# A change to a kernel

A Trainium2 kernel in raw Bass. Each change is traced through the code before it is run; then its result is given, and at the end why.

## The inputs

From the reference program:

~~~python
kernel_name = 'mk_recurrent_d2_jaxref_r8_718d5f'
~~~

The reference program's inputs, by name, type and shape:

~~~text
L0_attn_hidden_states: float32 [1, 1024, 256]
L0_attn_Wq: float32 [256, 2048]
L0_attn_bq: float32 [2048]
L0_attn_Wc: float32 [256, 1]
L0_attn_bc: float32 [1]
L0_attn_Wk: float32 [256, 128]
L0_attn_bk: float32 [128]
L0_attn_Wv: float32 [256, 128]
L0_attn_bv: float32 [128]
L0_attn_Wlk: float32 [256, 2048]
L0_attn_blk: float32 [2048]
L0_attn_Wlv: float32 [256, 2048]
L0_attn_blv: float32 [2048]
L0_attn_qn_w: float32 [128]
L0_attn_kn_w: float32 [128]
L0_attn_sink_k: float32 [16, 128]
L0_attn_sink_v: float32 [16, 128]
L0_attn_Wo: float32 [2048, 256]
L0_attn_bo: float32 [256]
L0_ffn_router_w: float32 [32, 256]
L0_ffn_gate_w: float32 [32, 96, 256]
L0_ffn_up_w: float32 [32, 96, 256]
L0_ffn_down_w: float32 [32, 256, 96]
L1_attn_Wq: float32 [2048, 256]
L1_attn_bq: float32 [2048]
L1_attn_Wk: float32 [512, 256]
L1_attn_bk: float32 [512]
L1_attn_Wv: float32 [512, 256]
L1_attn_bv: float32 [512]
L1_attn_Wo: float32 [256, 2048]
L1_attn_bo: float32 [256]
L1_attn_key_weights: float32 [32]
L1_ffn_weight: float32 [256, 256]
L1_ffn_lora_A: float32 [8, 16, 256]
L1_ffn_lora_B: float32 [8, 256, 16]
L1_ffn_router_w: float32 [8, 256]
~~~

## The kernel

This version passes the check below. Parts that the changes do not touch are left out, as marked.

~~~python
import numpy as np
import concourse.bass as bass
from concourse import mybir
from contextlib import ExitStack
F32 = mybir.dt.float32
BF16 = mybir.dt.bfloat16
FR = mybir.dt.float32r
I32 = mybir.dt.int32
U16 = mybir.dt.uint16
ALU = mybir.AluOpType
ACT = mybir.ActivationFunctionType
AX = mybir.AxisListType.X
P = 128
S = 1024
T = S // P
# ... lines 16 to 27 left out
G1, HPG, HD1 = 8, 4, 64
# ... lines 29 to 32 left out
def ge(eng, sem, value):
    if not isinstance(value, int) or value > 0:
        eng.wait_ge(sem, value)
class Link:
    def __init__(self, eng, sem, base=0):
        self.eng, self.sem, self.count, self.base = eng, sem, 0, base
# ... lines 39 to 57 left out
def build(nc, din, dout):
    with ExitStack() as ctx:
# ... lines 60 to 62 left out
        def sem(name):
            return ctx.enter_context(nc.semaphore(name))
# ... lines 65 to 105 left out
        PS = ctx.enter_context(nc.psum_tensor("PS", [P, 8, 512], F32))
# ... lines 107 to 111 left out
        def load(sp, dst, src):
            sp.dma_start(dst, src).then_inc(consts, 16)
            loads["n"] = loads.get("n", 0) + 1
        def layer_norm(tag, XN, with_loads):
# ... lines 116 to 120 left out
            with nc.Block() as block:
# ... lines 122 to 149 left out
                def _(dve):
# ... lines 151 to 161 left out
                    for t in range(T):
                        nc.vector.tensor_scalar(XN[:, t, :], X[:, t, :], MV[:, t, 0:1], SC[:, 1, t:t + 1],
                                                ALU.subtract, ALU.mult).then_inc(xn_ready, 1)
# ... lines 165 to 174 left out
                def _(act):
                    for t in range(T):
                        act.wait_ge(turned, t + 1)
                        nc.scalar.activation(XNT[:, :, t * P:(t + 1) * P],
                                             PS[:, t % 4, 0:D].rearrange("p (k n) -> p k n", k=KT),
                                             ACT.Copy).then_inc(copied, 1)
        def route(tag, LG, e0, E, K, compress):
# ... lines 182 to 208 left out
            with nc.Block() as block:
# ... lines 210 to 242 left out
                def _(act):
                    if compress:
                        act.wait_ge(c_max, 1)
                        nc.scalar.activation(MROW[0:1, 0:S], MROW[0:1, 0:S], ACT.Exp).then_inc(c_exp, 1)
# ... lines 247 to 249 left out
                    nc.scalar.activation(WT[0:E, :].rearrange("e (j n) -> e j n", j=2), PS[0:E, 1:3, :],
                                         ACT.Copy).then_inc(w_copied, 1)
# ... lines 252 to 265 left out
                def _(dve):
                    v = nc.vector
                    if compress:
# ... lines 269 to 272 left out
                        row = MROW[0:1, 0:S].rearrange("p (c r) -> p c r", r=RB)
# ... lines 274 to 277 left out
                        v.tensor_tensor(row, row, small.unsqueeze(2).to_broadcast([1, C0, RB]),
                                        ALU.subtract).then_inc(c_max, 1)
# ... lines 280 to 290 left out
                    v.tensor_tensor(buf(6), buf(0), each(T8[:, :, 0]), ALU.subtract).then_inc(shifted, 1)
# ... lines 292 to 294 left out
                    src, dst, step = 3, 4, 1
                    while step < E:
# ... lines 297 to 299 left out
                        src, dst, step = dst, src, 2 * step
# ... lines 301 to 342 left out
        MROW = BIG[:, 0:S + P + C0]
# ... lines 344 to 374 left out
        with nc.Block() as block:
            @block.sync
            def _(sp):
                def step(g, p):
                    ge(sp, h_used, UN * (g - 1))
                    sp.dma_start(WG[:, p], din["gate_t"][:, bass.ds(g * QKV, QKV)]
                                 .rearrange("(k p) n -> p k n", p=P)).then_inc(w_loaded[p], 16)
                    sp.dma_start(WU[:, p], din["up_t"][:, bass.ds(g * QKV, QKV)]
                                 .rearrange("(k p) n -> p k n", p=P)).then_inc(w_loaded[p], 16)
                    sp.dma_start(WD[:, p], din["down_t"][bass.ds(g * QKV, QKV), :]
                                 .rearrange("(c p) n -> p c n", p=P)).then_inc(w_loaded[p], 16)
                    for c, a, b, e in pieces:
                        sp.dma_start(WX[a:b, p, c, :],
                                     wt_dram[bass.ds(g * EG + e, 1), :].to_broadcast([b - a, S])
                                     ).then_inc(w_loaded[p], 16)
# ... lines 390 to 395 left out
            def _(pe):
                def down(v, p, c, n, first):
                    pe.wait_ge(h_ready, v + 1)
                    for j in range(4):
                        t = 4 * n + j
                        ins = nc.tensor.matmul(PS[:, t // 2, (t % 2) * D:(t % 2 + 1) * D],
                                               HU[:, n, j * P:(j + 1) * P], WD[:, p, c, :],
                                               start=(first and t % 2 == 0), stop=False, skip_group_check=True)
                    ins.then_inc(h_used, 1)
                def step(g, p):
                    pe.wait_ge(w_loaded[p], (g - p) * (8 * MOE_LOADS) + 16 * MOE_LOADS)
                    for c in range(CH):
                        for n in range(2):
                            v = g * UN + (2 * c + n)
                            s = (2 * c + n) % 2
                            for bank, w, used, done in ((4, WG, g_used, g_done), (5, WU, h_ready, u_done)):
                                ge(pe, used, v - 1)
                                for k in range(KT):
                                    ins = nc.tensor.matmul(PS[:, bank + 2 * s, :], w[:, p, k, c * P:(c + 1) * P],
                                                           XNT[:, k, n * 512:(n + 1) * 512],
                                                           start=(k == 0), stop=(k == KT - 1))
                                ins.then_inc(done, 1)
                            if c or n:
                                q = 2 * c + n - 1
                                down(v - 1, p, q // 2, q % 2, isinstance(g, int) and g == 0 and q < 2)
                            elif not (isinstance(g, int) and g == 0):
                                down(v - 1, 1 - p, CH - 1, 1, False)
# ... lines 423 to 429 left out
            def _(act):
                def step(g):
                    for q in range(UN):
                        v = g * UN + q
                        act.wait_ge(g_done, v + 1)
                        ge(act, h_ready, v - 1)
                        nc.scalar.activation(SG[:, q % 2, :], PS[:, 4 + 2 * (q % 2), :], ACT.Silu).then_inc(g_used, 1)
# ... lines 437 to 444 left out
            def _(dve):
                def step(g, p):
                    dve.wait_ge(w_loaded[p], (g - p) * (8 * MOE_LOADS) + 16 * MOE_LOADS)
                    for q in range(UN):
                        v = g * UN + q
                        c, n = q // 2, q % 2
                        dve.wait_ge(g_used, v + 1)
                        nc.vector.tensor_tensor(SG[:, q % 2, :], SG[:, q % 2, :],
                                                WX[:, p, c, n * 512:(n + 1) * 512], ALU.mult).then_inc(hu_link, 1)
                        dve.wait_ge(hu_link, v + 1)
                        dve.wait_ge(u_done, v + 1)
                        ge(dve, h_used, v - 1)
                        nc.vector.tensor_tensor(HU[:, q % 2, :], SG[:, q % 2, :], PS[:, 5 + 2 * (q % 2), :],
                                                ALU.mult).then_inc(h_ready, 1)
# ... lines 459 to 477 left out
        B_PJ, B_QK, B_S, B_PT, B_CTX = 0, 2, 3, 5, 6
# ... lines 479 to 481 left out
        with nc.Block() as block:
# ... lines 483 to 489 left out
            def _(dve):
# ... lines 491 to 496 left out
                for a in range(2):
                    v.tensor_tensor(C0T[:, :, a * HD0:(a + 1) * HD0], tcos,
                                    wn[:, a:a + 1, :].to_broadcast([P, T, HD0]), ALU.mult)
                    for b in range(2):
                        v.tensor_tensor(S0T[:, :, a * ROPE0 + 32 * b:a * ROPE0 + 32 * b + 32],
                                        tsin[:, :, 32 * b:32 * b + 32],
                                        wn[:, a:a + 1, 32 * (1 - b):32 * (1 - b) + 32].to_broadcast([P, T, 32]),
# ... lines 504 to 506 left out
        def real(h, n):
            return not isinstance(h, int) or 0 <= h < n
        with nc.Block() as block:
            @block.sync
            def _(sp):
                def step(h, p):
                    ge(sp, biased, T * (h - 1))
                    sp.dma_start(WR[:, p], din["w0"][:, bass.ds(h * QKV, QKV)]
                                 .rearrange("(k p) n -> p k n", p=P)).then_inc(wq_loaded[p], 16)
                    sp.dma_start(BR[:, p, :], din["b0"][bass.ds(h, 1), :].to_broadcast([P, QKV])
                                 ).then_inc(wq_loaded[p], 16)
# ... lines 518 to 523 left out
            def _(pe):
                def project(h, p, t):
                    if t == 0:
                        pe.wait_ge(wq_loaded[p], (h - p) * 16 + 32)
                    ge(pe, biased, T * h + t - 1)
                    for k in range(KT):
                        ins = nc.tensor.matmul(PS[:, B_PJ + t % 2, 0:QKV], XNT[:, k, t * P:(t + 1) * P],
                                               WR[:, p, k, :], start=(k == 0), stop=(k == KT - 1))
                    ins.then_inc(projected, 1)
                def turn(h, t):
                    pe.wait_ge(roped, 2 * h + (t // 4 + 1))
                    ge(pe, qkt_ready, T * h + t)
# ... lines 536 to 538 left out
                def scores(h, p, t):
                    b = B_S + t % 2
                    pe.wait_ge(qkt_ready, T * h + t + 1)
                    ge(pe, expd, T * h + t - 1)
# ... lines 543 to 550 left out
                def turn_p(h, t):
                    pe.wait_ge(p_ready, T * h + t + 1)
                    ge(pe, pt_ready, T * h + t)
# ... lines 554 to 557 left out
                def values(h, p, t):
# ... lines 559 to 561 left out
                    if t % 4 == 0:
                        ge(pe, ctx_copied, 2 * h + t // 4 - 1)
# ... lines 564 to 569 left out
                def step(i, p):
                    for t in range(T):
                        if real(i, H0):
                            project(i, p, t)
                        h, u = lagged(i, t, LAG_TURN)
                        if real(h, H0):
                            turn(h, u)
                        h, u = lagged(i, t, LAG_SCORES)
                        if real(h, H0):
                            scores(h, 1 - p if t >= LAG_SCORES else p, u)
                        h, u = lagged(i, t, LAG_TURN_P)
                        if real(h, H0):
                            turn_p(h, u)
                        h, u = lagged(i, t, LAG_VALUES)
                        if real(h, H0):
                            values(h, 1 - p if t >= LAG_VALUES else p, u)
# ... lines 586 to 593 left out
            def _(dve):
                v = nc.vector
                def bias(h, p, t):
                    if t == 0:
                        dve.wait_ge(wq_loaded[p], (h - p) * 16 + 32)
                    ge(dve, ctx_done, T * (h - 2) + min(t + 2, T))
                    dve.wait_ge(projected, T * h + t + 1)
                    v.tensor_tensor(RAW[:, p, t, :], PS[:, B_PJ + t % 2, 0:QKV], BR[:, p, :],
# ... lines 602 to 613 left out
                def rope(h, p, f):
                    n = 2 * h + f
                    dve.wait_ge(swapped, n + 1)
                    ge(dve, turned, T * (h - 1) + 4 * f + 4)
                    tt = slice(4 * f, 4 * f + 4)
# ... lines 619 to 630 left out
                def normalise(h, t):
                    s, u = t % 2, T * h + t
                    dve.wait_ge(expd, u + 1)
                    v.reciprocal(RS[:, s, :], LS[:, s, :]).then_inc(recip_link, 1)
# ... lines 635 to 641 left out
                def step(i, p):
                    for t in range(T):
                        h, u = lagged(i, t, LAG_SCORES + 1)
                        if real(h, H0):
                            normalise(h, u)
                        if real(i, H0):
                            bias(i, p, t)
                        if t == 0 and real(i - 1, H0):
                            rope(i - 1, 1 - p, 0)
                        if t == 4 and real(i - 1, H0):
                            rope(i - 1, 1 - p, 1)
                        h, u = lagged(i, t, LAG_SCORES)
                        if real(h, H0):
                            maxima(h, u)
                        h, u = lagged(i, t, LAG_VALUES + 1)
                        if u % 4 == 3 and real(h, H0):
                            copy_ctx(h, u // 4)
                        if t == 4 and real(i, H0):
                            square_sums(i, p, 0)
                        if t == 0 and real(i - 1, H0):
                            square_sums(i - 1, 1 - p, 1)
# ... lines 663 to 670 left out
            def _(act):
                def square(h, p, f):
                    n = 2 * h + f
                    act.wait_ge(biased, T * h + 4 * f + 4)
                    ge(act, roped, n)
                    tt = slice(4 * f, 4 * f + 4)
# ... lines 677 to 680 left out
                def copy_qk(h, t):
                    act.wait_ge(turned, T * h + t + 1)
                    nc.scalar.activation(QKT[:, :, t * P:(t + 1) * P],
                                         PS[:, B_QK, 0:256].rearrange("p (a n) -> p a n", a=2),
                                         ACT.Copy).then_inc(qkt_ready, 1)
                def exps(h, t):
                    s, u = t % 2, T * h + t
                    act.wait_ge(maxed, u + 1)
                    ge(act, p_turned, u - 1)
# ... lines 690 to 693 left out
                def copy_pt(h, t):
                    s, u = t % 2, T * h + t
                    act.wait_ge(p_turned, u + 1)
                    ge(act, ctx_done, u - 1)
                    lo = 0 if t else P
                    nc.scalar.activation(PT0[:, s, lo:2 * P], PS[:, B_PT, lo:2 * P], ACT.Copy)
                    nc.scalar.activation(PT0[0:C0 + 1, s, 2 * P:3 * P], PS[0:C0 + 1, B_PT, 2 * P:3 * P],
                                         ACT.Copy).then_inc(pt_ready, 1)
                def step(i, p):
                    for t in range(T):
                        h, u = lagged(i, t, LAG_TURN)
                        if real(h, H0):
                            copy_qk(h, u)
                        h, u = lagged(i, t, LAG_SCORES)
                        if real(h, H0):
                            exps(h, u)
                        h, u = lagged(i, t, LAG_TURN_P)
                        if real(h, H0):
                            copy_pt(h, u)
                        if t == 3 and real(i, H0):
                            square(i, p, 0)
                        if t == 7 and real(i, H0):
                            square(i, p, 1)
# ... lines 717 to 724 left out
            def _(pool):
                g = nc.gpsimd
                def scale(h, p, f):
                    n = 2 * h + f
                    link = Link(pool, nrm_link, n * (RSQRT_TENSOR_STEPS + 1))
                    tt = slice(4 * f, 4 * f + 4)
                    pool.wait_ge(summed, n + 1)
                    r = NRM[:, 2, f, :]
                    rsqrt_tensor_steps(g, link, r, NRM[:, 0, f, :], NRM[:, 1, f, :], NRM[:, 3, f, :], NC)
                    x = RAW[:, p, tt, 0:256].rearrange("p t (a d) -> p a t d", a=2)
                    for a in range(2):
                        ins = g.tensor_tensor(x[:, a], x[:, a], r.rearrange("p (a t) -> p a t", a=2)[:, a, :]
                                              .unsqueeze(2).to_broadcast([P, 4, HD0]), ALU.mult)
                    link(ins)
                    sw = TMP[:].rearrange("p a n -> p (a n)")[:, 0:512].rearrange("p (t a d) -> p t a d", t=4, a=2)
                    for a in range(2):
                        for b in range(2):
                            ins = g.tensor_tensor(sw[:, :, a, 32 * b:32 * b + 32],
                                                  x[:, a, :, 32 * (1 - b):32 * (1 - b) + 32],
                                                  S0T[:, tt, a * ROPE0 + 32 * b:a * ROPE0 + 32 * b + 32], ALU.mult)
                    ins.then_inc(swapped, 1)
                def sinks(h, p):
                    ge(pool, scored, T * (h - 1))
                    g.tensor_copy(CK[:, p, C0:C0 + 1], SKT[:, bass.ds(h, 1)]).then_inc(sink_k_set, 1)
                    pool.wait_ge(sink_k_set, h + 1)
                    ge(pool, ctx_done, T * (h - 1))
                    g.tensor_copy(CV[C0:C0 + 1, p, :], SVR[C0:C0 + 1, bass.ds(h * HD0, HD0)]).then_inc(sink_v_set, 1)
                    pool.wait_ge(sink_v_set, h + 1)
                def step(i, p):
                    if real(i - 1, H0):
                        scale(i - 1, 1 - p, 1)
                    if real(i, H0):
                        sinks(i, p)
                        scale(i, p, 0)
# ... lines 759 to 764 left out
        def output(tag, OT, WO, store):
# ... lines 766 to 768 left out
            with nc.Block() as block:
# ... lines 770 to 777 left out
                def _(pe):
                    for t in range(T):
                        ge(pe, used_o, t - 1)
# ... lines 781 to 806 left out
        W16 = BIG[:, 0:S].rearrange("p (j n) -> p j n", j=2)
        AXW = BIG[:, S:2 * S].rearrange("p (j n) -> p j n", j=2)
        with nc.Block() as block:
            @block.tensor
            def _(pe):
# ... lines 812 to 820 left out
                for t in range(T):
                    ge(pe, f_silu, t - 3)
# ... lines 823 to 828 left out
            def _(act):
                act.wait_ge(f_wide, 1)
                nc.scalar.activation(W16, PS[:, 0:2, :], ACT.Copy).then_inc(f_w, 1)
# ... lines 832 to 835 left out
            def _(dve):
                dve.wait_ge(f_w, 1)
                dve.wait_ge(f_ax, 1)
                for j in range(2):
                    nc.vector.scalar_tensor_tensor(out=AXW[:, j, :], in0=PS[:, 2 + j, :], scalar=SCALING1,
# ... lines 841 to 850 stand in the diff
        BR1 = sb1("BR1", [P, 2, QKV])
        KW = sb1("KW", [P, 2, HPG])
        KC = sb1("KC", [P, HPG])
        T1 = sb1("T1", [P, T, 2 * HD1])
        C1T, S1T = T1[:, :, 0:HD1], T1[:, :, HD1:2 * HD1]
        WO1A = sb1("WO1A", [P, NPAIR // 2, D])
        WO1B = XNT[:].rearrange("p k s -> p (k s)").rearrange("p (h n) -> p h n", n=D)
# ... lines 858 to 868 stand in the diff
        q_turned, q_upper, q_split = sem("q1_turned"), sem("q1_upper"), sem("q1_split")
# ... lines 870 to 876 stand in the diff
        NT = 4
        B_PJ, B_O, B_M, B_ST, B_T = 0, 1, 2, 4, 7
        PIECES = []
        for half in range(2):
            for j in range(NT * (half + 1)):
                first = max(half * 512, j * P)
                PIECES.append((half, j, first, (half + 1) * 512 - first,
                               PIECES[-1][4] + PIECES[-1][3] if PIECES else 0))
        NC1 = len(PIECES)
        M_PIECES = [(t, 0, (t + 1) * P, True) for t in range(NT)]
        for t in range(NT, T):
            M_PIECES += [(t, 512, (t - NT + 1) * P, True), (t, 0, 512, False)]
# ... lines 889 to 895 stand in the diff
        SLOT_Q = (10, 11)
        HEADS_Q, HEADS_M, HEADS_MT = 3, 2, 1
# ... lines 898 to 903 stand in the diff
            @block.sync
            def _(sp):
                sp.dma_start(C1T, din["cos1"].rearrange("(t p) d -> p t d", p=P)).then_inc(t1_loaded, 16)
                sp.dma_start(S1T, din["sin1"].rearrange("(t p) d -> p t d", p=P)).then_inc(t1_loaded, 16)
                def load_weights(g, p):
                    if not isinstance(g, int) or g >= 2:
                        sp.wait_ge(biased, T * (g - 1))
                    sp.dma_start(WR1[:, p], din["w1"][:, bass.ds(g * QKV, QKV)]
                                 .rearrange("(k p) n -> p k n", p=P)).then_inc(w1_loaded[p], 16)
                    sp.dma_start(BR1[:, p, :], din["b1"][bass.ds(g, 1), :].to_broadcast([P, QKV])
                                 ).then_inc(w1_loaded[p], 16)
                    sp.dma_start(KW[:, p, :], din["kw"][bass.ds(g, 1), :].to_broadcast([P, HPG])
                                 ).then_inc(w1_loaded[p], 16)
                def step(i, p):
                    for hh in range(HPG):
                        n = HPG * i + hh
                        if hh == 0 and real(i + 1, G1):
                            load_weights(i + 1, 1 - p)
# ... lines 922 to 929 stand in the diff
                sp.dma_start(WO1A[:], wo1[:, 0:NPAIR // 2, :]).then_inc(wo1_loaded, 16)
                with sp.Fori(1, G1 - 2, 2) as i:
                    step(i, 1)
                    step(i + 1, 0)
# ... lines 934 to 939 stand in the diff
                def scores(n, hh, p, c):
                    half, j, first, w, _at = PIECES[c]
                    bank = PS[:, B_ST + c % 3, 0:w]
                    if c == 0:
# ... lines 944 to 955 stand in the diff
                def maxima(n, hh, p, g, c):
                    t, first, w, last = M_PIECES[c]
                    if c == 0:
                        pe.wait_ge(q_split, 2 * n + 1)
                        if hh == 0:
                            pe.wait_ge(k_split, 2 * g + 2)
                    if c == NT:
                        pe.wait_ge(q_split, 2 * n + 2)
                    ge(pe, m_reduced, NC1 * n + c - 1)
                    bank = PS[:, B_M + c % 2, 0:w]
                    ins = nc.tensor.matmul(bank, QH[0:HD1, hh, t * P:(t + 1) * P],
                                           KH[0:HD1, p, first:first + w], start=True, stop=not last)
                    if last:
                        ins = nc.tensor.matmul(bank[:, w - P:w], IDB[:], MASK1[:], start=False, stop=True)
                    ins.then_inc(m_scored, 1)
                def turn_maxima(n, s):
                    pe.wait_ge(m_ready, n + 1)
                    ge(pe, q_split, at_most(2 * (n + HEADS_Q - HEADS_MT - 1) + 1, 2 * NHEAD))
                    nc.tensor.transpose(PS[0:T, B_T, 0:P], MN[:, s, :], ID[:]).then_inc(m_turned, 1)
                def values(n, p, c):
# ... lines 976 to 984 stand in the diff
                def project(g, p, t):
                    if t == 0:
                        pe.wait_ge(w1_scaled, g + 1)
                        ge(pe, q_split, 2 * (HPG * (g - 1) + PJ_HH + HEADS_Q))
                    ge(pe, biased, T * g + t)
                    for k in range(KT):
                        ins = nc.tensor.matmul(PS[:, B_PJ, 0:QKV], XNT[:, k, t * P:(t + 1) * P],
                                               WR1[:, p, k, :], start=(k == 0), stop=(k == KT - 1))
                    ins.then_inc(projected, 1)
                def turn_k(g, b):
                    pe.wait_ge(roped, T * g + NT * (b + 1))
                    if b == 0:
                        ge(pe, m_copied, HPG * (g - 1) + PJ_HH + HEADS_MT + 1)
                    else:
                        pe.wait_ge(biased, T * g + T)
                    for t in range(NT * b, NT * b + NT):
                        ins = nc.tensor.transpose(PS[:, B_PJ if b else B_T, (t % NT) * P:(t % NT + 1) * P],
                                                  ROT1[:, t, NQ - HD1:NQ + HD1], ID[:])
                    ins.then_inc(k_turned, 1)
                def turn_q(h, g, n, slot, b, hh):
                    if b == 0 and hh != PJ_HH:
                        ge(pe, m_copied, n + HEADS_MT + 1)
                    if b == 1:
                        ge(pe, q_split, 2 * h)
                    if hh == PJ_HH:
                        pe.wait_ge(k_split, 2 * g + 1 + b)
                    for t in range(NT * b, NT * b + NT):
                        ins = nc.tensor.transpose(PS[:, B_PJ if b else B_T, (t % NT) * P:(t % NT + 1) * P],
                                                  ROT1[:, t, slot * HD1:(slot + 2) * HD1], ID[:])
                    ins.then_inc(q_turned, 1)
                def step(i, p):
                    for hh in range(HPG):
                        n = HPG * i + hh
                        for c in range(NC1):
                            if real(n, NHEAD):
                                scores(n, hh, p, c)
                            h, k, s, g = head_at(i, p, hh, HEADS_M)
                            if real(h, NHEAD):
                                maxima(h, k, s, g, c)
                            h, k, s, g = head_at(i, p, hh, HEADS_MT)
                            if c == SLOT_MT and real(h, NHEAD):
                                turn_maxima(h, k % 2)
                            h, k, s, g = head_at(i, p, hh, -1)
                            for piece in VALUES_LATE:
                                if c == 0 and real(h, NHEAD):
                                    values(h, s, piece)
                            for piece in VALUES.get(c, []):
                                if real(n, NHEAD):
                                    values(n, p, piece)
                            if hh == PJ_HH and real(i + 1, G1):
                                if c < T:
                                    project(i + 1, 1 - p, c)
                                if c in SLOT_K:
                                    turn_k(i + 1, SLOT_K.index(c))
                            h, k, s, g = head_at(i, p, hh, HEADS_Q)
                            if c in SLOT_Q and real(h, NHEAD):
                                turn_q(h, g, n, k, SLOT_Q.index(c), hh)
                for i in (-1, 0):
                    step(i, i % 2)
                with pe.Fori(1, G1 - 2, 2) as i:
                    step(i, 1)
                    step(i + 1, 0)
                step(G1 - 1, 1)
                step(G1, 0)
            @block.vector
            def _(dve):
                v = nc.vector
                def reduce_maxima(n, s, c):
                    t, _first, w, last = M_PIECES[c]
                    if c == 0:
                        ge(dve, m_turned, n - 1)
                    dve.wait_ge(m_scored, NC1 * n + c + 1)
                    dst = MN[:, s, t:t + 1] if t < NT or not last else MN2[:, s, t - NT:t - NT + 1]
                    v.tensor_reduce(dst, PS[:, B_M + c % 2, 0:w], AX, ALU.max, negate=True).then_inc(m_reduced, 1)
# ... lines 1059 to 1061 left out
                def bias(g, p, t):
                    if t == 0:
                        ge(dve, o_done, 2 * HPG * (g - 1))
                    ge(dve, roped, T * g + t - SWAPS + 1)
                    dve.wait_ge(projected, T * g + t + 1)
                    v.tensor_tensor(V1[:, p, t, 0:HD1], PS[:, B_PJ, NQ + HD1:QKV], BR1[:, p, NQ + HD1:QKV], ALU.add)
                    v.tensor_tensor(RAW1[:, t % SWAPS, :], PS[:, B_PJ, 0:NQ + HD1], BR1[:, p, 0:NQ + HD1],
                                    ALU.add).then_inc(biased, 1)
                def rope(g, t):
                    n = T * g + t
                    if t == 0:
                        ge(dve, q_turned, 2 * HPG * g)
                        ge(dve, k_turned, 2 * g)
                    dve.wait_ge(biased, n + 1)
                    dve.wait_ge(swapped, n + 1)
                    v.tensor_tensor(ROT1[:, t, :].rearrange("p (h d) -> p h d", d=HD1),
                                    RAW1[:, t % SWAPS, :].rearrange("p (h d) -> p h d", d=HD1),
                                    C1T[:, t:t + 1, :].to_broadcast([P, HPG + 1, HD1]), ALU.mult).then_inc(rope_link, 1)
                    dve.wait_ge(rope_link, n + 1)
# ... lines 1081 to 1102 stand in the diff
                        for c in range(NC1):
                            h, k, s, g = head_at(i, p, hh, HEADS_M)
                            if real(h, NHEAD):
                                reduce_maxima(h, k % 2, c)
                            h, k, s, g = head_at(i, p, hh, HEADS_Q - 1)
# ... lines 1108 to 1117 stand in the diff
                                if ROPE_LAG <= c < T + ROPE_LAG:
                                    rope(i + 1, c - ROPE_LAG)
                                for b in range(2):
                                    if c == SLOT_K[b] + 1:
                                        lower_k(i + 1, 1 - p, b)
                            h, k, s, g = head_at(i, p, hh, HEADS_Q)
                            if c == NC1 - 1 and real(h, NHEAD):
# ... lines 1125 to 1133 stand in the diff
                with dve.Fori(1, G1 - 2, 2) as i:
                    step(i, 1)
                    step(i + 1, 0)
                step(G1 - 1, 1)
                step(G1, 0)
            @block.scalar
            def _(act):
                def exps(n, c):
                    half, _j, _first, w, at = PIECES[c]
                    if c in (0, NT):
                        ge(act, o_done, 2 * n - 1 + half)
                    act.wait_ge(scored, NC1 * n + c + 1)
                    nc.scalar.activation(PT[:, at:at + w], PS[:, B_ST + c % 3, 0:w], ACT.Exp).then_inc(expd, 1)
                def copy_maxima(h, s):
# ... lines 1148 to 1163 stand in the diff
                        for c in range(NC1):
                            if real(n, NHEAD):
                                exps(n, c)
# ... lines 1167 to 1172 stand in the diff
                            if c in SLOT_Q and real(h, NHEAD):
                                upper_q(h, k, SLOT_Q.index(c))
                for i in (-1, 0):
                    step(i, i % 2)
                with act.Fori(1, G1 - 2, 2) as i:
# ... lines 1178 to 1183 stand in the diff
                def scale_weights(g, p):
                    pool.wait_ge(w1_loaded[p], (g - p) * 24 + 48)
                    g_.tensor_tensor(KW[:, p, :], KW[:, p, :], KC[:], ALU.mult).then_inc(w1_link, 1)
                    pool.wait_ge(w1_link, g + 1)
                    for cols in [WR1[:, p, k, 0:NQ] for k in range(KT)] + [BR1[:, p, 0:NQ]]:
                        x = cols.rearrange("p (h d) -> p h d", d=HD1)
                        ins = g_.tensor_tensor(x, x, KW[:, p, :].unsqueeze(2).to_broadcast([P, HPG, HD1]), ALU.mult)
                    ins.then_inc(w1_scaled, 1)
                def swap(g, t):
                    n = T * g + t
                    pool.wait_ge(biased, n + 1)
                    ge(pool, roped, n - 1)
                    x = RAW1[:, t % SWAPS, :].rearrange("p (h d) -> p h d", d=HD1)
                    y = TMP[:, t % 2, 0:NQ + HD1].rearrange("p (h d) -> p h d", d=HD1)
                    for b in range(2):
                        ins = g_.tensor_tensor(y[:, :, 32 * b:32 * b + 32], x[:, :, 32 * (1 - b):32 * (1 - b) + 32],
                                               S1T[:, t:t + 1, 32 * b:32 * b + 32].to_broadcast([P, HPG + 1, 32]),
                                               ALU.mult)
                    ins.then_inc(swapped, 1)
                def step(g, p):
                    scale_weights(g, p)
                    for t in range(T):
                        swap(g, t)
                pool.wait_ge(ones_set, 1)
# ... lines 1208 to 1210 left out
                with pool.Fori(2, G1 - 1, 2) as g:
                    step(g, 0)
                    step(g + 1, 1)
        output("out1", OT1, [WO1A[:, c, :] for c in range(NPAIR // 2)] + [WO1B[:, c, :] for c in range(NPAIR // 2)],
               True)
def rope_tables(pos, half, rest, dim):
    inv = (np.float32(1.0) / np.power(np.float32(10000.0), np.arange(half, dtype=np.float32) * np.float32(2.0)
# ... lines 1218 to 1223 left out
def layouts(a):
# ... lines 1225 to 1242 left out
    q = a["L1_attn_Wq"].reshape(G1, HPG * HD1, D)
    k, v = (a[f"L1_attn_W{n}"].reshape(G1, HD1, D) for n in "kv")
    out["w1"] = c(np.concatenate([q, k, v], 1).reshape(G1 * QKV, D).T)
    out["b1"] = c(np.concatenate([a["L1_attn_bq"].reshape(G1, HPG * HD1), a["L1_attn_bk"].reshape(G1, HD1),
                                  a["L1_attn_bv"].reshape(G1, HD1)], 1))
    out["wo1"], out["bo1"] = c(a["L1_attn_Wo"].T), c(a["L1_attn_bo"])
    out["kw"] = c(a["L1_attn_key_weights"].reshape(G1, HPG))
# ... lines 1250 to 1265 left out
    out["cos0"], out["sin0"] = rope_tables(np.arange(S), ROPE0 // 2, HD0 - ROPE0, ROPE0)
    out["cos_e"], out["sin_e"] = rope_tables(ends, ROPE0 // 2, HD0 - ROPE0, ROPE0)
    out["cos1"], out["sin1"] = rope_tables(np.arange(S), HD1 // 2, 0, HD1)
    return out
def kernel(**inputs):
# ... lines 1271 to 1276 left out
    for name, a in layouts({k: _np.asarray(v) for k, v in inputs.items()}).items():
        arrays[f"in_{name}"] = a
        din[name] = nc.dram_tensor(f"in_{name}", a.shape, _mybir.dt.from_np(a.dtype), kind="ExternalInput").ap()
    out = nc.dram_tensor("out", (S, D), F32, kind="ExternalOutput").ap()
    build(nc, din, out)
    r = _run(nc, [arrays], core_ids=[0])
    return r.results[0]["out"].reshape(1, S, D)
~~~

## The check

Each version is built for the chip and then run in the instruction-level simulator with its race detector on. The run must end, and the outputs must be finite and agree with the reference within bounds. A version can fail by a data race, a semaphore race, a deadlock, NaN or inf, wrong values, a read of memory that it has not written, or a refusal by the build. The simulator fills memory that was never written with NaN and refuses most reads of bytes that still belong to an earlier tile. The race detector takes semaphore waits and drains, with what follows from them, as order. Queue order serves between TensorE's matmuls and transposes, except in the row-tile case below; on another engine it does not order a compute instruction's write after an earlier compute instruction's read, whatever the distance. It also counts as data races, when nothing orders them, two engines on one PSUM bank and 32-partition quadrant, reads included; two matmuls from different row tiles of one tiling mode into one bank and quadrant; and two Pool instructions in which different Q7 cores both read or both write the same 16 partitions, the cores being counted from each operand's start partition. A wait on an engine's compute instruction covers its earlier compute instructions. Most reads of SBUF or PSUM bytes last written under another tensor's name are refused, padding included.

## Change 1, to the kernel above

~~~diff
--- before.py
+++ after.py
@@ -841,10 +841,12 @@
                                                    in1=W16[:, j, :], op0=ALU.mult, op1=ALU.mult).then_inc(f_axw, 1)
         layer1_ffn.close()
         sb1 = allocator(ctx)
-        QH, QL = sb1("QH", [HD1 + 1, HPG, S], FR), sb1("QL", [HD1 + 1, HPG, S], FR)
-        KH, KL = sb1("KH", [HD1 + 1, 2, S], FR), sb1("KL", [HD1 + 1, 2, S], FR)
+        QH = sb1("QH", [P, HPG, S], FR)
+        QL = sb1("QL", [HD1 + 1, HPG, S], FR)
+        KHL = sb1("KHL", [P, 2, S], FR)
+        KH = sb1("KH", [HD1 + 1, 2, S], FR)
         PT = sb1("PT", [P, 36 * P])
-        V1 = sb1("V1", [P, 2, T, P])
+        V1 = sb1("V1", [P, 2, T, HD1 + 1])
         RAW1 = sb1("RAW1", [P, 3, QKV - HD1])
         ROT1 = sb1("ROT1", [P, T, QKV - HD1])
         WR1 = sb1("WR1", [P, 2, KT, QKV])
@@ -858,11 +860,13 @@
         MN = sb1("MN", [P, 2, T])
         MN2 = sb1("MN2", [P, 2, T // 2])
         MT = sb1("MT", [T, 2, P], FR)
-        RS1 = sb1("RS1", [HD1, 512])
+        recip_dram = nc.dram_tensor("reciprocals", (1, S), F32, kind="Internal").ap()
+        ROWS = sb1("ROWS", [P, S])
+        SR = sb1("SR", [P, 2, S // P])
         w1_loaded = [sem("w1_loaded_even"), sem("w1_loaded_odd")]
         t1_loaded, wo1_loaded, w1_scaled, w1_link = (sem("t1_loaded"), sem("wo1_loaded"), sem("w1_scaled"),
                                                      sem("w1_scale_link"))
-        ones_set = sem("ones_set")
+        ones_set, o_scaled = sem("ones_set"), sem("o1_scaled")
         projected, biased, swapped = sem("projected1"), sem("biased1"), sem("swapped1")
         rope_link, roped = sem("rope1_link"), sem("roped1")
         k_turned, k_upper, k_split = sem("k1_turned"), sem("k1_upper"), sem("k1_split")
@@ -870,7 +874,9 @@
         m_scored, m_reduced, m_ready = sem("m1_scored"), sem("m1_reduced"), sem("m1_ready")
         m_turned, m_copied, m_loaded = sem("m1_turned"), sem("m1_copied"), sem("m1_loaded")
         scored, expd = sem("scored1"), sem("expd1")
-        o_done, recip_done, o_scaled = sem("o1_done"), sem("recip1_done"), sem("o1_scaled")
+        o_done, o_copied, sum_copied = sem("o1_done"), sem("o1_copied"), sem("sum1_copied")
+        sum_spread, recip_done, recip_stored, recip_loaded = (sem("sum1_spread"), sem("recip1_done"), sem("recip1_row"),
+                                                           sem("recip1_loaded"))
         OT1 = BIG[:].rearrange("p (c s) -> p c s", c=NPAIR)
         NQ = HPG * HD1
         NHEAD = G1 * HPG
@@ -889,7 +895,8 @@
         SLOT_MT = 0
         VALUES = {2: [0], 3: [1], 4: [2], 5: [3], 7: [4, 5], 8: [6], 9: [7], 10: [8], 11: [9]}
         VALUES_LATE = [10, 11]
-        SLOT_SCALE = (6, 1)
+        SLOT_COPY = (6, 1)
+        SLOT_RECIP, SLOT_SCALE = 4, 10
         PJ_HH = 1
         ROPE_LAG = 2
         SLOT_K = (8, 10)
@@ -898,6 +905,8 @@
         SWAPS = 3
         def head_at(i, p, hh, ahead):
             return HPG * i + hh + ahead, (hh + ahead) % HPG, (p + (hh + ahead) // HPG) % 2, i + (hh + ahead) // HPG
+        def sum_row(hh):
+            return slice(HD1, HD1 + 1) if hh % 2 == 0 else slice(HD1 + 32, HD1 + 33)
         def at_most(count, limit):
             return min(count, limit) if isinstance(count, int) else count
         with nc.Block() as block:
@@ -922,8 +931,19 @@
                         h, slot, _s, _g = head_at(i, p, hh, HEADS_MT)
                         if real(h, NHEAD):
                             sp.wait_ge(m_copied, h + 1)
-                            sp.dma_start(QH[HD1:HD1 + 1, slot, :].bitcast(F32),
+                            sp.dma_start(QL[HD1:HD1 + 1, slot, :].bitcast(F32),
                                          MT[0:T, slot % 2, :].bitcast(F32)).then_inc(m_loaded, 16)
+                        h, slot, _s, _g = head_at(i, p, hh, -1)
+                        if real(h, NHEAD):
+                            row = ROWS[sum_row(slot)]
+                            sp.wait_ge(sum_copied, 2 * h + 2)
+                            sp.dma_start(SR[:, 0, :], row).then_inc(sum_spread, 16)
+                            sp.wait_ge(recip_done, h + 1)
+                            sp.dma_start(recip_dram.rearrange("o (p c) -> (o p) c", p=P), SR[:, 1, :]
+                                         ).then_inc(recip_stored, 16)
+                            sp.wait_ge(recip_stored, 16 * h + 16)
+                            sp.dma_start(ROWS[0:HD1, :], recip_dram.to_broadcast([HD1, S])
+                                         ).then_inc(recip_loaded, 16)
                 for i in (-1, 0):
                     step(i, i % 2)
                 wo1 = din["wo1"].rearrange("(h p) n -> p h n", p=P)
@@ -934,6 +954,7 @@
                 sp.wait_ge(biased, T * G1)
                 sp.dma_start(WO1B, wo1[:, NPAIR // 2:NPAIR, :]).then_inc(wo1_loaded, 16)
                 step(G1 - 1, 1)
+                step(G1, 0)
                 sp.wait_ge(wo1_loaded, 32)
             @block.tensor
             def _(pe):
@@ -944,12 +965,11 @@
                         pe.wait_ge(m_loaded, 16 * (n + 1))
                         pe.wait_ge(ones_set, 1)
                     ge(pe, expd, NC1 * n + c - 2)
-                    kh, kl = KH[:, p, j * P:(j + 1) * P], KL[:, p, j * P:(j + 1) * P]
-                    qh, ql = QH[:, hh, first:first + w], QL[:, hh, first:first + w]
                     own = j * P >= half * 512
-                    nc.tensor.matmul(bank, kh, qh, start=True, stop=False)
-                    nc.tensor.matmul(bank, kl, qh, start=False, stop=False)
-                    ins = nc.tensor.matmul(bank, kh, ql, start=False, stop=not own)
+                    nc.tensor.matmul(bank, KHL[:, p, j * P:(j + 1) * P], QH[:, hh, first:first + w],
+                                     start=True, stop=False)
+                    ins = nc.tensor.matmul(bank, KH[:, p, j * P:(j + 1) * P], QL[:, hh, first:first + w],
+                                           start=False, stop=not own)
                     if own:
                         ins = nc.tensor.matmul(bank[:, 0:P], MASK1[:], IDB[:], start=False, stop=True)
                     ins.then_inc(scored, 1)
@@ -976,9 +996,9 @@
                     half, j, first, w, at = PIECES[c]
                     pe.wait_ge(expd, NC1 * n + c + 1)
                     if j == 0:
-                        ge(pe, o_scaled, 2 * n + half)
+                        ge(pe, o_copied, 2 * n + half)
                     end = j == NT * (half + 1) - 1
-                    ins = nc.tensor.matmul(PS[:, B_O, first - half * 512:512], V1[:, p, j, :], PT[:, at:at + w],
+                    ins = nc.tensor.matmul(PS[0:HD1 + 1, B_O, first - half * 512:512], V1[:, p, j, :], PT[:, at:at + w],
                                            start=(j == 0), stop=end)
                     if end:
                         ins.then_inc(o_done, 1)
@@ -1081,22 +1101,30 @@
                     v.tensor_tensor(ROT1[:, t, :], ROT1[:, t, :], TMP[:, t % 2, 0:NQ + HD1], ALU.add)\
                         .then_inc(roped, 1)
                 def lower_k(g, p, b):
-                    dve.wait_ge(k_upper, 2 * g + b + 1)
+                    dve.wait_ge(k_upper, 4 * g + 2 * b + 2)
                     dst = slice(b * 512, b * 512 + 512)
-                    v.tensor_tensor(KL[0:HD1, p, dst], PS[HD1:P, B_PJ if b else B_T, :], KH[0:HD1, p, dst].bitcast(F32),
-                                    ALU.subtract).then_inc(k_split, 1)
+                    v.tensor_tensor(KHL[HD1:P, p, dst], PS[HD1:P, B_PJ if b else B_T, :],
+                                    KH[0:HD1, p, dst].bitcast(F32), ALU.subtract).then_inc(k_split, 1)
                 def lower_q(h, slot, b):
-                    dve.wait_ge(q_upper, 2 * h + b + 1)
+                    dve.wait_ge(q_upper, 4 * h + 2 * b + 2)
                     dst = slice(b * 512, b * 512 + 512)
                     v.tensor_tensor(QL[0:HD1, slot, dst], PS[0:HD1, B_PJ if b else B_T, :],
                                     QH[0:HD1, slot, dst].bitcast(F32), ALU.subtract).then_inc(q_split, 1)
-                def scale(n, pair, hh, half):
+                def rows_of(pair, hh, cols):
+                    return OT1[HD1 * (hh % 2):HD1 * (hh % 2) + HD1, bass.ds(pair, 1), cols]
+                def copy_outputs(n, pair, hh, half):
                     dve.wait_ge(o_done, 2 * n + half + 1)
-                    v.reciprocal(RS1[:], PS[HD1:P, B_O, :]).then_inc(recip_done, 1)
-                    dve.wait_ge(recip_done, 2 * n + half + 1)
-                    v.tensor_tensor(OT1[HD1 * (hh % 2):HD1 * (hh % 2) + HD1, bass.ds(pair, 1),
-                                        half * 512:half * 512 + 512],
-                                    PS[0:HD1, B_O, :].unsqueeze(1), RS1[:].unsqueeze(1), ALU.mult).then_inc(o_scaled, 1)
+                    v.tensor_scalar(rows_of(pair, hh, slice(half * 512, half * 512 + 512)),
+                                    PS[0:HD1, B_O, :].unsqueeze(1), 1.0, None, ALU.mult).then_inc(o_copied, 1)
+                def reciprocals(n):
+                    dve.wait_ge(sum_spread, 16 * n + 16)
+                    ge(dve, o_scaled, n)
+                    v.reciprocal(SR[:, 1, :], SR[:, 0, :]).then_inc(recip_done, 1)
+                def scale(n, pair, hh):
+                    dve.wait_ge(o_copied, 2 * n + 2)
+                    dve.wait_ge(recip_loaded, 16 * n + 16)
+                    v.tensor_tensor(rows_of(pair, hh, slice(0, S)), rows_of(pair, hh, slice(0, S)),
+                                    ROWS[0:HD1, :].unsqueeze(1), ALU.mult).then_inc(o_scaled, 1)
                 def step(i, p):
                     for hh in range(HPG):
                         n = HPG * i + hh
@@ -1108,10 +1136,16 @@
                             if c == 0 and real(h, NHEAD):
                                 lower_q(h, k, 1)
                             h, k, s, g = head_at(i, p, hh, -1)
-                            if c == SLOT_SCALE[1] and real(h, NHEAD):
-                                scale(h, HPG // 2 * i + (hh - 1) // 2, k, 1)
-                            if c == SLOT_SCALE[0] and real(n, NHEAD):
-                                scale(n, HPG // 2 * i + hh // 2, hh, 0)
+                            pair = HPG // 2 * i + (hh - 1) // 2
+                            if real(h, NHEAD):
+                                if c == SLOT_COPY[1]:
+                                    copy_outputs(h, pair, k, 1)
+                                if c == SLOT_RECIP:
+                                    reciprocals(h)
+                                if c == SLOT_SCALE:
+                                    scale(h, pair, k)
+                            if c == SLOT_COPY[0] and real(n, NHEAD):
+                                copy_outputs(n, HPG // 2 * i + hh // 2, hh, 0)
                             if hh == PJ_HH and real(i + 1, G1):
                                 if c < T:
                                     bias(i + 1, 1 - p, c)
@@ -1125,9 +1159,7 @@
                                 lower_q(h, k, 0)
                 v.memset(KC[:], float(HD1) ** -0.5)
                 v.memset(KH[HD1:HD1 + 1, :, :].bitcast(F32), 1.0)
-                v.memset(KL[HD1:HD1 + 1, :, :].bitcast(F32), 0.0)
-                v.memset(QL[HD1:HD1 + 1, :, :].bitcast(F32), 0.0)
-                v.memset(V1[:, :, :, HD1:P], 1.0).then_inc(ones_set, 1)
+                v.memset(V1[:, :, :, HD1:HD1 + 1], 1.0).then_inc(ones_set, 1)
                 dve.wait_ge(t1_loaded, 32)
                 for i in (-1, 0):
                     step(i, i % 2)
@@ -1148,16 +1180,23 @@
                     act.wait_ge(m_turned, h + 1)
                     ge(act, m_loaded, 16 * (h - 1))
                     nc.scalar.activation(MT[:, s, :], PS[0:T, B_T, 0:P], ACT.Copy).then_inc(m_copied, 1)
+                def copy_sums(n, hh, half):
+                    act.wait_ge(o_copied, 2 * n + half + 1)
+                    ge(act, sum_spread, 16 * (n - 1))
+                    nc.scalar.activation(ROWS[sum_row(hh), half * 512:half * 512 + 512], PS[HD1:HD1 + 1, B_O, :],
+                                         ACT.Copy).then_inc(sum_copied, 1)
                 def upper_k(g, p, b):
                     ge(act, scored, NC1 * HPG * (g - 1))
                     act.wait_ge(k_turned, 2 * g + b + 1)
-                    nc.scalar.activation(KH[0:HD1, p, b * 512:b * 512 + 512], PS[HD1:P, B_PJ if b else B_T, :],
-                                         ACT.Copy).then_inc(k_upper, 1)
+                    dst, bank = slice(b * 512, b * 512 + 512), B_PJ if b else B_T
+                    nc.scalar.activation(KHL[0:HD1, p, dst], PS[HD1:P, bank, :], ACT.Copy).then_inc(k_upper, 1)
+                    nc.scalar.activation(KH[0:HD1, p, dst], PS[HD1:P, bank, :], ACT.Copy).then_inc(k_upper, 1)
                 def upper_q(h, slot, b):
                     ge(act, scored, NC1 * (h - HPG + 1))
                     act.wait_ge(q_turned, 2 * h + b + 1)
-                    nc.scalar.activation(QH[0:HD1, slot, b * 512:b * 512 + 512], PS[0:HD1, B_PJ if b else B_T, :],
-                                         ACT.Copy).then_inc(q_upper, 1)
+                    for rows in (slice(0, HD1), slice(HD1, P)):
+                        nc.scalar.activation(QH[rows, slot, b * 512:b * 512 + 512], PS[0:HD1, B_PJ if b else B_T, :],
+                                             ACT.Copy).then_inc(q_upper, 1)
                 def step(i, p):
                     for hh in range(HPG):
                         n = HPG * i + hh
@@ -1167,6 +1206,11 @@
                             h, k, s, g = head_at(i, p, hh, HEADS_MT)
                             if c == SLOT_MT and real(h, NHEAD):
                                 copy_maxima(h, k % 2)
+                            h, k, s, g = head_at(i, p, hh, -1)
+                            if c == SLOT_COPY[1] and real(h, NHEAD):
+                                copy_sums(h, k, 1)
+                            if c == SLOT_COPY[0] and real(n, NHEAD):
+                                copy_sums(n, hh, 0)
                             if hh == PJ_HH and c in SLOT_K and real(i + 1, G1):
                                 upper_k(i + 1, 1 - p, SLOT_K.index(c))
                             h, k, s, g = head_at(i, p, hh, HEADS_Q)
@@ -1178,6 +1222,7 @@
                     step(i, 1)
                     step(i + 1, 0)
                 step(G1 - 1, 1)
+                step(G1, 0)
             @block.gpsimd
             def _(pool):
                 g_ = nc.gpsimd
~~~

### Trace

1. The diff, hunk by hunk.
- Allocations: QH becomes [P, HPG, S], KHL [P, 2, S] replaces KL, KH and QL stay at 65 rows, and V1 narrows to 65 columns.
- Buffers and semaphores: RS1 goes. ROWS, SR and the DRAM tensor `recip_dram` arrive, with `o_copied`, `sum_copied`, `sum_spread`, `recip_stored`, `recip_loaded`.
- Slots: `SLOT_COPY = (6, 1)`, `SLOT_RECIP, SLOT_SCALE = 4, 10`, and `sum_row` gives partition 64 or 96.
- sync: the maxima row goes to QL row 64. Four new transfers are spread, store and broadcast load with waits, and `step(G1, 0)` is added.
- tensor: scores use two matmuls instead of three. `values` writes PS[0:65, bank 1] and waits on `o_copied`.
- vector: `lower_k` and `lower_q` counts double. `scale` splits into `copy_outputs`, `reciprocals`, `scale`. Two memsets go.
- scalar: `copy_sums` is new, `upper_k` and `upper_q` do two copies each, and `step(G1, 0)` is added.

2. Space per partition. V1 goes from 8192 to 4160 bytes and RS1 frees 2048. ROWS adds 4096 and SR adds 64. KHL takes KL's 8192. The net change is -1920 bytes, so there is no pressure.

3. Does the score arithmetic still hold? KHL rows 0-63 are upper K and rows 64-127 are lower K. QH holds upper Q in both halves. The first product is therefore KH·QH + KL·QH. The second contracts 65 rows: KH·QL plus row 64, 1.0 times the maxima row. Row 64 of KH is memset to 1.0 before `ones_set`, and row 64 of QL comes from the DMA behind `m_loaded`, on which PE waits at c == 0. The dropped memset of QL row 64 is not missed, since the DMA fills [8,128] into all 1024 elements. This closes.

4. Do the doubled counts match? `upper_k` increments twice per b, so after (g, b) the count is 4g + 2b + 2, which is exactly the wait in `lower_k`. `upper_q` does the same with h. `lower_k` has one SBUF and one PSUM input, output at partition 64. PE waits `k_split` 2g+2 and `q_split` 2n+2 in `maxima`, and those follow both ACT copies. Rewriting a Q slot waits `scored` at NC1*(h-3), and K waits on NC1*HPG*(g-1), so the old reads are finished. Closed.

5. The reciprocal chain on sync. For head h: `sum_copied` 2h+2, spread, `recip_done` h+1, store, `recip_stored` 16h+16, load. `reciprocals(n)` waits `o_scaled` n, so SR[:,1] and ROWS[0:64] are not rewritten while in use; head 0 has no such wait and needs none. The sum row alternates 64 and 96, and `copy_sums` waits `sum_spread` 16(n-1), i.e. heads up to n-2 are spread. Each DMA semaphore has one transfer outstanding. DRAM is stored before it is loaded. SP issues the maxima row of head n+1 before waiting on head n-1's sums, and those come from ACT at c == 1 of iteration n, so no cycle appears. The last head, 31, is finished in `step(G1, 0)`, which both sync and scalar gained.

6. Bank 1 (B_O), who touches it now? PE writes PS[0:65, 1, ...]. DVE reads PS[0:64, 1, :] in `copy_outputs`. ACT reads `PS[HD1:HD1 + 1, B_O, :]`, partition 64, quadrant 2. DVE and ACT are ordered by `act.wait_ge(o_copied, 2 * n + half + 1)`. The question is what holds PE's next group until ACT has read.

7. Run head 0, half 0. Pieces 0-3 are half 0 and pieces 4-11 are half 1, with piece 4 having j = 0. `VALUES` places piece 3 at c = 5 and `7: [4, 5]`. After piece 3 `o_done` is 1. DVE at c = 6 copies, and `o_copied` becomes 1. ACT's `copy_sums(0, 0, 0)` waits for `o_copied` 1, then reads partition 64. PE at c = 7, piece 4, executes `ge(pe, o_copied, 2 * n + half)` = 1. Both are released by the same increment. PE's piece 4 is a start matmul over columns 0:512 of partitions 0-64, the bytes ACT is reading. Nothing on PE waits `sum_copied`.

8. Could `expd` close it, since a wait on an ACT instruction covers earlier ACT ones? ACT's order is exps(0,6), `copy_sums(0,0,0)`, exps(0,7). Only an `expd` count of 8 or more covers the copy. Piece 4 waits `expd` 5. `scores` at c = 7 waits `expd` 12*0 + 7 - 2 = 5. Earlier pieces wait less. The count 8 is first asked for by piece 7, at c = 9, two pieces of matmuls too late. The gap is not closed by `expd`.

9. Other waits on PE up to c = 7: `maxima` waits `m_reduced`, a DVE semaphore. DVE does not wait on `sum_copied`, and its waits on `q_upper` and `sum_spread` come from earlier work or at other slots. `m_copied` comes at c = 0 on ACT, before the copy. `project` waits `biased`, a DVE count. No path leads from `copy_sums(n, ·, 0)` to piece 4.

10. A middle trip, n = 9, half 0: piece 4 waits `o_copied` 19 and `expd` 113. `copy_sums(9, 1, 0)` also waits `o_copied` 19 and sits after exps index 6, i.e. `expd` 115. Same gap. Half 1: `copy_sums(n,·,1)` stands after exps(n+1, 1), while piece 0 of head n+1 at c = 2 waits `expd` 12(n+1)+1 and `o_copied` 2n+2, and `scores` there waits 12(n+1). The same gap recurs at every head except after the last, where no later `values` follows.

11. Could partition separation save it? PE's 65-row output reaches quadrant 2, and ACT reads partition 64 in it. The Trainium skill's page on PSUM says two engines on one bank and 32-partition quadrant at once collide, reads included, and that the hardware does not arbitrate. The bytes themselves also overlap. The old code had DVE read both the outputs and the sums before `o_scaled`, so one DVE count covered all readers. The new count covers only the DVE reader.

12. Weighing. Scores, counts, space and the DMA chain hold. The one fault is PE's start matmul of the next group on bank 1 against ACT's read of partition 64, both released by the same `o_copied` value, unordered from head 0 onward. The detector should report this before any value comparison, so the forecast is a data race.

Verdict before the run: it fails with a data race (chance of passing: 4 in 100).

### Result

The version failed with a data race.

~~~text
PsumBankConflict: PSUM bank conflict (core 0): PE WRITE(PS) and the earlier Activation READ(PS) both use PSUM bank 1, partitions 64-95, and nothing orders them: the earlier instruction is Activation instruction #812 and engine PE is only synchronized with Activation instructions through #809.
Prior Instruction I-8369 : ACT Activation wait:S[o1_copied]>=1 out=[dt.float32@ROWS_set+65536:[[1024, 1], [1, 512]]] in=[dt.float32@PS_set+262656:[[4096, 1], [1, 512]], 0, 1, 0] func=ActivationFunctionType.Copy  update:S[sum1_copied]++1
Current Instruction I-4419 :  PE Matmult wait:S[o1_copied]>=1 out=[dt.float32@PS_set+512:[[4096, 65], [1, 512]]] in=[dt.float32@PT_set+1280:[[4608, 128], [1, 512]], dt.float32@V1_set:[[1040, 128], [1, 65]]] start_tensor_calc=True stop_tensor_calc=False tile_size=(128, 128) tile_position=(0, 0) 
~~~

## Trying a fix

Steps 6 to 8 found it: PE's start matmul and ACT's `Copy` from PS both wait `o1_copied` >= 1 and use bank 1, partitions 64-95. PE is synchronized through Activation #809, while the read is #812. PE must wait for `sum1_copied`, whose increment follows both readers.

~~~diff
--- before.py
+++ after.py
@@ -997,5 +997,5 @@
                     pe.wait_ge(expd, NC1 * n + c + 1)
                     if j == 0:
-                        ge(pe, o_copied, 2 * n + half)
+                        ge(pe, sum_copied, 2 * n + half)
                     end = j == NT * (half + 1) - 1
                     ins = nc.tensor.matmul(PS[0:HD1 + 1, B_O, first - half * 512:512], V1[:, p, j, :], PT[:, at:at + w],
~~~

`copy_sums` increments `sum_copied` once per half, in the order of `o_copied`, after waiting for that DVE copy, so count 2n + half covers both readers. ACT reaches its copies at c = 6 and c = 1, and PE asks at c = 7 and c = 2; the scores ACT needs are already issued, so no cycle appears. Remaining risk: a second fault in the DMA chain or in odd heads' `scale`, whose SBUF inputs start at partitions 64 and 0. Chance of passing: 88 in 100.

The patched version passed the check.

The pass confirms that the wait on `sum_copied` orders the reported pair and that its counts cause no deadlock; the patched version was not run on a chip. It cures the fault and gives up the overlap of the next group with ACT's read. Another place to mend is odd heads' `scale`: the Trainium skill's page on VectorE says the compiler back end refuses a `tensor_tensor` whose SBUF inputs start at different partitions, here 64 and 0. The check passed the patched version all the same, so its build did not refuse that line.

## Why change 1 failed

The deciding rule is in the check and in the Trainium skill's PSUM page: two engines on one bank and 32-partition quadrant must be ordered, reads included. Before the change DVE read outputs and sums before `o_scaled`, so PE's single wait covered every reader. That page reports a collision error and wrong data on trn2, so a chip could show either too, if the two accesses met (not run).

The trace in hindsight. Steps 7 and 8 decided it, naming the very pair reported, by the right cause.

Two counts are false. Step 1 says "Four new transfers"; the sync hunk adds three, the spread, the store and the broadcast load, and retargets the existing maxima row. Step 8 says "two pieces of matmuls too late"; piece 7 at c = 9 is three pieces after piece 4, since pieces 4, 5 and 6 run first. Neither touches the finding.

The pass of the patched version settles for the simulator the doubts closed in steps 3 to 5 over scores, doubled counts and the reciprocal chain. Step 5 did not look at the start partitions of `scale`'s inputs. The half 1 gap of step 10 follows from the same wait, but the message does not show it. No step rested on left-out lines.

To carry over. When a change moves one of a PSUM bank's reads to another engine, check that the matmul reusing that bank and quadrant is ordered after every reader, by its own wait or by what follows from other waits, and not only after the count that also released the new reader.
